# A change to a kernel

A Trainium2 kernel in raw Bass. Each change is traced through the code before it is run; then its result is given, and at the end why.

## The inputs

From the reference program:

~~~python
kernel_name = 'mk_recurrent_d2_jaxref_r8_05c400'
~~~

The reference program's inputs, by name, type and shape:

~~~text
L0_attn_X: float32 [4, 1024, 128]
L0_attn_W_qkv: float32 [128, 3072]
L0_attn_W_out: float32 [1024, 128]
L0_ffn_router_w: float32 [8, 128]
L0_ffn_w_fc: float32 [8, 512, 128]
L0_ffn_w_proj: float32 [8, 128, 512]
L0_ffn_shared_fc: float32 [512, 128]
L0_ffn_shared_proj: float32 [128, 512]
L1_attn_dt: float32 [64]
L1_attn_A: float32 [64]
L1_attn_Bmat: float32 [128, 64]
L1_attn_C: float32 [64, 128]
L1_attn_D: float32 [128]
L1_attn_norm_w: float32 [128]
L1_ffn_w_gate: float32 [352, 128]
L1_ffn_w_up: float32 [352, 128]
L1_ffn_w_down: float32 [128, 352]
~~~

## The kernel

This version passes the check below. Parts that the changes do not touch are left out, as marked.

~~~python
import concourse.bass as bass
from concourse import mybir
from contextlib import ExitStack
F32 = mybir.dt.float32
F32R = mybir.dt.float32r
U32 = mybir.dt.uint32
ALU = mybir.AluOpType
ACT = mybir.ActivationFunctionType
AX = mybir.AxisListType
B, T, D = 4, 1024, 128
NT = B * T
P = 128
TILES = NT // P
TPB = T // P
CH = 512
NCH = NT // CH
H, DH = 16, 64
PAIRS = H // 2
# ... lines 19 to 25 stand in the diff
IB = [(0, 128), (128, 128), (256, 96)]
# ... lines 27 to 29 left out
def attention_early(nc, ctx, g):
    sb, pb, sem = g.scope(ctx)
    g.qkv = sb("qkv_raw", [P, PAIRS, 3, 2 * DH], F32)
    g.wout = sb("wout_raw", [P, PAIRS, D], F32)
    g.w_hi = sb("w_hi", [P, 2, 2 * DH], F32R)
    g.w_lo = sb("w_lo", [P, 2, 2 * DH], F32R)
    g.wv_hi = sb("wv_hi", [P, PAIRS, 2 * DH], F32R)
    g.wv_lo = sb("wv_lo", [P, PAIRS, 2 * DH], F32R)
    g.wo = [sb(f"wo{i}", [P, D], F32) for i in range(2)]
# ... lines 39 to 44 stand in the diff
    g.V = [sb(f"V{p}", [P, TPB, 2 * DH], F32) for p in range(2)]
    g.attn_w_in = sem("attn_w_in")
# ... lines 47 to 50 left out
def rest_of_w_qkv(nc, g, src):
    nc.gpsimd.tensor_tensor(g.w_lo[:, :, :].rearrange("p c d -> p (c d)"), src,
                            g.w_hi[:, :, :].rearrange("p c d -> p (c d)").bitcast(F32), ALU.subtract).then_inc(g.wlo_staged, 1)
def layer0_norm_and_router(nc, ctx, g):
    sb, pb, sem = g.scope(ctx)
    x_tok = g.x_tok[:, :].rearrange("p (n d) -> p n d", d=D)
# ... lines 57 to 74 left out
    before = sb("before", [P, P], F32)
    ones = sb("ln_ones", [P, P], F32)
# ... lines 77 to 83 stand in the diff
    fills = sb("fills", [P, E], F32)
    ends = sb("ends", [P, E], F32)
# ... lines 86 to 93 left out
    ps_lg = [pb(f"ps_lg{i}", [P, TPB * E]) for i in range(2)]
# ... lines 95 to 102 stand in the diff
    rstd_done = sem("rstd_done")
    xn_done = sem("xn_done")
    xt_ready = sem("xt_ready")
    hi_done = sem("hi_done")
    lo_done = sem("lo_done")
# ... lines 108 to 117 left out
    def cols(b):
        return slice(b * T, (b + 1) * T)
    with nc.Block() as block:
        @block.sync
        def _(sp):
            for b in range(B):
                sp.dma_start(x_tok[:, tiles(b), :], g.inp["X"][b].rearrange("(n p) d -> p n d", p=P)).then_inc(x_in[b], 16)
                if b == 0:
                    for dst, src in ((g.ident, "ident_d"), (rw_raw, "router_wT"), (iota8, "iota8_d"), (before, "before_d"),
                                     (tile_no, "tile_no_d"), (row_no, "row_no_d")):
                        sp.dma_start(dst[:, :], g.inp[src]).then_inc(consts_in, 16)
                    sp.dma_start(carry[:, :, :], g.inp["carry_d"]).then_inc(consts_in, 16)
# ... lines 130 to 140 stand in the diff
            pool.wait_ge(mh_done, 1)
            for b in range(B):
                pool.wait_ge(var_done, b + 1)
# ... lines 144 to 153 stand in the diff
            nc.gpsimd.memset(g.probs[:, :, :, :], 0.0).then_inc(g.preset, 1)
# ... lines 155 to 157 left out
            pool.sem_inc(g.add_done, ADD0 - 1)
# ... lines 159 to 162 left out
        def _(act):
# ... lines 164 to 170 stand in the diff
            nc.scalar.activation(g.w_hi[:, :, :], g.qkv[:, 0, 0:2, :], ACT.Copy).then_inc(g.w_staged, 1)
            act.wait_ge(gap_done, B)
            nc.scalar.activation(ratio[:, :], gap[:, :], ACT.Exp).then_inc(ratio_done, 1)
        @block.vector
        def _(v):
# ... lines 176 to 198 left out
            def low(b):
                v.wait_ge(hi_done, b + 1)
                nc.vector.tensor_tensor(g.xl[:, cols(b)], ps_t[b % 2][:, :], g.xh[:, cols(b)].bitcast(F32), ALU.subtract).then_inc(lo_done, 1)
# ... lines 202 to 271 left out
        def _(pe):
# ... lines 273 to 300 left out
            pe.wait_ge(picks_done, B)
# ... lines 302 to 305 left out
def expert_tiles(nc, ctx, g, routed):
    sb, pb, sem = g.scope(ctx)
# ... lines 308 to 338 stand in the diff
    ps_o = [pb(f"{tag}ps_o{i}", [P, CH]) for i in range(NO)]
# ... lines 340 to 349 stand in the diff
    hi_done = sem(tag + "hi_done")
    lo_done = sem(tag + "lo_done")
    down_done = sem(tag + "down_done")
    o_done = sem(tag + "o_done")
    y_ready = sem(tag + "y_ready")
# ... lines 355 to 366 stand in the diff
        gate_done = sem("gate_done")
    def is_int(i, value):
        return isinstance(i, int) and i == value
# ... lines 370 to 378 stand in the diff
        return near(i, q, NB)
    def turns(eng, body):
        body(0)
        if LAST > 1:
# ... lines 383 to 402 stand in the diff
                pe.wait_ge(x_in[s], i * 16 + 16)
# ... lines 404 to 419 stand in the diff
                    xh, xl = x_hi[s % NX][:, :], x_lo[s % NX][:, :]
# ... lines 421 to 427 left out
                nc.tensor.matmul(z, wl[:, w], xh, start=False, stop=True).then_inc(z_ready, 1)
# ... lines 429 to 440 stand in the diff
                nc.tensor.matmul(o, wh[:, w], h_hi[:, q % NH, :], start=j == 0, stop=False)
                nc.tensor.matmul(o, wl[:, w], h_hi[:, q % NH, :], start=False, stop=False)
                nc.tensor.matmul(o, wh[:, w], h_lo[:, q % NH, :], start=False, stop=j == FT - 1).then_inc(down_done, 1)
            def token_rows(i, s):
                pe.wait_ge(o_done, NO + i * NS + s + 1)
                pe.wait_ge(y_done, i * NS + s + 1)
# ... lines 447 to 454 stand in the diff
                        tokens(*tile(i, s + 1))
                    if blk(i, q - LAG):
# ... lines 457 to 489 stand in the diff
            def relu(i, q):
                act.wait_ge(z_ready, i * NB + q + 1)
                act.wait_ge(sq_done, i * NB + q + 1)
                nc.scalar.activation(r[:, q % NZ, :], ps_z[q % NZ][:, :], ACT.Relu).then_inc(relu_done, 1)
            def high(i, q):
                act.wait_ge(sq_done, NZ + i * NB + q + 1)
                act.wait_ge(down_done, i * NB + q + 1)
                nc.scalar.activation(h_hi[:, q % NH, :], r2[:, q % NH, :], ACT.Copy).then_inc(hi_done, 1)
            def result(i, s):
                act.wait_ge(down_done, NH + (i * NS + s + 1) * FT)
                if routed:
                    act.wait_ge(y_ready, i * NS + s + 1)
                    dst = oT[s % NO][:, :]
# ... lines 503 to 650 stand in the diff
    KT = T // P
# ... lines 652 to 657 stand in the diff
    P0 = 2
    PRESETS = 6
    HEADS = [slice(x * DH, (x + 1) * DH) for x in range(2)]
    qkv, wout, w_hi, w_lo, wv_hi, wv_lo, wo = g.qkv, g.wout, g.w_hi, g.w_lo, g.wv_hi, g.wv_lo, g.wo
    probs, psum_k, mask, ones, ones_r, mxw, V = g.probs, g.psum_k, g.mask, g.ones, g.ones_r, g.mxw, g.V
    w_in, preset, w_staged, wlo_staged, add_done = g.attn_w_in, g.preset, g.w_staged, g.wlo_staged, g.add_done
# ... lines 664 to 670 left out
    raw = sb("attn_raw", [P, CH], F32)
# ... lines 672 to 678 stand in the diff
    ps_v = pb("ps_v", [P, CH])
    ps_x = pb("ps_x", [P, CH])
# ... lines 681 to 693 left out
    picked = sem("picked")
# ... lines 695 to 700 stand in the diff
    LIST = [name for names in VISIT for name in names]
    FIRST = ["K0", "Q0", "K1", "V0", "V1", "Q1", "V2", "max0", "V3"]
    FIRST_MAX = {"Q0": range(0, 4), "K1": range(4, KT)}
    LAST = ["out0", "den1", "out1"]
# ... lines 705 to 737 left out
    with nc.Block() as block:
        @block.sync
# ... lines 740 to 745 stand in the diff
                n = i * 2
                sp.wait_ge(v_ready, n * 2 + 1)
                move(1)
# ... lines 749 to 756 stand in the diff
                names = FIRST if n is None else LAST if n is N else LIST
# ... lines 758 to 908 left out
        def _(act):
# ... lines 910 to 914 left out
            def read(n, name, par):
# ... lines 916 to 918 left out
                if name[0] in "KQ":
                    nc.scalar.activation((k_hi if name[0] == "K" else q_hi)[par][:, chunk(name)], ps_x[:, :], ACT.Copy).then_inc(hi_done, 1)
                elif name[0] == "V":
                    two = int(name[1]) + (0 if n is None else 2 - 2 * par)
                    rows = V_next[:, two * 2:two * 2 + 2, :].rearrange("p t d -> p (t d)")
                    if n is not None and two == 0:
                        act.wait_ge(v_moved[1], n // 2 * 16 + 16)
# ... lines 926 to 931 stand in the diff
            act.wait_ge(preset, PRESETS)
            nc.scalar.activation(warm[:, :], ones[:, 0:1], ACT.Exp)
            act.sem_inc(p_done, P0)
            for name in FIRST:
                read(None, name, 0)
                if name == "V2":
                    nc.scalar.activation(w_hi[:, :, :], qkv[:, 1, 0:2, :], ACT.Copy).then_inc(w_staged, 1)
            for n, par in pairs(act):
                for t in range(STEPS):
# ... lines 941 to 953 left out
                    if p == VISITS // 2:
                        act.wait_ge(attn_done, n * 2 + 2)
# ... lines 956 to 961 stand in the diff
            read(N, "den1", 0)
        @block.gpsimd
        def _(pool):
# ... lines 965 to 981 stand in the diff
# ... lines 982 to 995 left out
        def _(v):
# ... lines 997 to 1005 left out
            def low(n, name, par):
                hi, lo = (k_hi, k_lo) if name[0] == "K" else (q_hi, q_lo)
                v.wait_ge(hi_done, rounded(n, name))
                nc.vector.tensor_tensor(lo[par][:, chunk(name)], ps_x[:, :], hi[par][:, chunk(name)].bitcast(F32), ALU.subtract).then_inc(xv_done, 1)
            def shifts(n, name):
                hf = int(name[3])
                v.wait_ge(x_ready, nth(n, name))
                nc.vector.tensor_tensor(shift[hf][:, :].rearrange("p (j q) -> p j q", j=4),
                                        ps_x[:, 0:P].unsqueeze(1).to_broadcast([P, 4, P]),
                                        mask[:, :].unsqueeze(2).to_broadcast([P, 4, P]), ALU.mult).then_inc(shift_done, 1)
                v.wait_ge(shift_done, 1 if n is None else n * 2 + (2 if hf else 3))
                v.sem_inc(xv_done, 1)
            def inverse(n, hf, part):
                cols = slice(part * P, (part + 1) * P)
                v.wait_ge(xa_done, reads(n, f"den{hf}"))
# ... lines 1021 to 1026 stand in the diff
                v.wait_ge(raw_done, k)
                nc.vector.tensor_tensor(attn[:, :], raw[:, :], rden[:, :], ALU.mult).then_inc(attn_done, 1)
            def add_out(n, name):
                pair = (n + N - 1) % N
# ... lines 1031 to 1037 stand in the diff
                if name[0] in "KQ":
                    low(None, name, 0)
# ... lines 1040 to 1045 left out
            for n, par in pairs(v):
# ... lines 1047 to 1069 left out
                step(9)
# ... lines 1071 to 1076 stand in the diff
                step(13)
# ... lines 1078 to 1114 left out
def layer1(nc, ctx, g):
    sb, pb, sem = g.scope(ctx)
# ... lines 1117 to 1121 left out
    LAST = NCH - 1
# ... lines 1123 to 1172 left out
    ps_x = ps_a[:, 0:CH]
# ... lines 1174 to 1177 left out
    x_in = [sem(f"x1_in{b}") for b in range(B)]
    c_in = sem("l1_consts_in")
    w_in = sem("l1_weights_in")
# ... lines 1181 to 1194 left out
    y_ready = sem("y_ready")
    y_done = sem("y_done")
# ... lines 1197 to 1217 left out
    o_done = sem("o_done")
    stored = sem("stored")
    def rows(b):
        return slice(b * TPB, (b + 1) * TPB)
    def blocks(ap):
        return ap.rearrange("p (n k) -> p n k", k=BLK)
# ... lines 1224 to 1233 left out
    def first(c):
# ... lines 1235 to 1248 left out
    with nc.Block() as block:
# ... lines 1250 to 1266 left out
        def _(pool):
# ... lines 1268 to 1314 left out
            def body(c):
                n = streams_before(c)
                if not first(c):
                    pool.wait_ge(hT_ready, c)
                for i, end in enumerate((A_END, 2 * QS if no_input(c) else B_END)):
                    pool.wait_ge(q_step, steps_before(c) + end)
                    scaled(hq[:, i * HT:(i + 1) * HT, :].rearrange("p t (n k) -> p (t n) k", k=BLK), q_h[i],
                           n + i).then_inc(hq_done, 1)
                    if i == 0 and not last(c):
                        hidden(c + 1, 0)
                        hidden(c + 1, 1)
                if not no_input(c):
                    quantised_input(c + 3, steps_before(c) + X_END, n + 2)
            chunks(body)(pool)
        @block.scalar
        def _(act):
# ... lines 1331 to 1334 left out
            def weights():
                act.wait_ge(wT_ready, 1)
                for k in range(2):
                    nc.scalar.activation(wT_gu[:, k * INNER:(k + 1) * INNER], ps_c[:, k * CH:k * CH + INNER], ACT.Copy)
                for j, (lo, n) in enumerate(IB):
                    ins = nc.scalar.activation(wT_dn[0:n, j, :], ps_d[0:n, j * P:(j + 1) * P], ACT.Copy)
                ins.then_inc(wT_done, 1)
# ... lines 1342 to 1364 left out
            def gate(c):
                act.wait_ge(dn_ready, c + 1)
                if not first(c):
                    act.wait_ge(pr2_done, c)
                nc.scalar.activation(g1[:, :], ps_x, ACT.Silu).then_inc(g1_done, 1)
# ... lines 1370 to 1395 left out
            def body(c):
                if not first(c):
                    gate(c - 1)
                if not no_hidden(c):
                    input_T(c + 2)
                if first(c):
                    recurrence(0)
                if not no_result(c):
                    finish(c - 2)
                act.wait_ge(hT_ready, c + 1)
                for j, (lo, n) in enumerate(IB):
                    ins = nc.scalar.activation(hqT[0:n, j, :], ps_h[j][0:n, :], ACT.Copy)
                ins.then_inc(hT_done, 1)
                if not no_hidden(c):
                    gate_up(c + 2)
                if first(c):
                    recurrence(1)
# ... lines 1413 to 1417 left out
        def _(v):
# ... lines 1419 to 1436 left out
            def moments(b):
# ... lines 1438 to 1442 left out
                gate = g.gate[:, b * T:(b + 1) * T]
# ... lines 1444 to 1488 left out
            def body(c):
                hA, hB = ((h[:, bass.ds(c % 2, 1), i * HT:(i + 1) * HT, :].rearrange("p a t (n k) -> p (a t n) k", k=BLK),
                           *(a[:] for a in q_h[i])) for i in range(2))
                v.wait_ge(h_done, c * TC + HT)
                if not first(c):
                    v.wait_ge(hq_done, 2 * c - 1)
                quantise(nc, v, q_step, steps_before(c), [hA])
                if not no_result(c):
                    gated(c - 2)
                v.wait_ge(h_done, c * TC + TC)
                if not first(c):
                    v.wait_ge(hq_done, 2 * c)
                if no_input(c):
                    quantise(nc, v, q_step, steps_before(c) + QS, [hB])
                else:
                    v.wait_ge(xq_done, c + 3)
                    quantise(nc, v, q_step, steps_before(c) + QS, [hB, (input_rows(c + 3), *(a[:] for a in q_x))])
                if first(c):
                    states_of(1)
# ... lines 1508 to 1520 left out
        def _(pe):
# ... lines 1522 to 1528 left out
            def weights():
                pe.wait_ge(wq_done, 2)
                pe.wait_ge(ud_done, 1)
                for k in range(2):
                    for j, (lo, n) in enumerate(IB):
                        nc.tensor.transpose(ps_c[:, k * CH + lo:k * CH + lo + n], wq_gu[0:n, 3 * k + j, :], g.ident[0:n, 0:n])
                for j, (lo, n) in enumerate(IB):
                    ins = nc.tensor.transpose(ps_d[0:n, j * P:(j + 1) * P], wq_dn[:, lo:lo + n], g.ident[:, :])
                ins.then_inc(wT_ready, 1)
            def state_inputs(b):
# ... lines 1539 to 1550 left out
                for k in range(HALF):
                    cols = slice(k * CH, (k + 1) * CH)
# ... lines 1553 to 1567 left out
            def token_rows(c):
                pe.wait_ge(pr2_done, c + 1)
                for t in range(TC):
                    o = ps_o[:, t * P:(t + 1) * P]
                    nc.tensor.matmul(o, pr2[:, t * P:(t + 1) * P], g.ident[:, :], start=True, stop=False)
                    ins = nc.tensor.matmul(o, g.ident[:, :], x1[:, bass.ds(c * TC + t, 1), :].rearrange("p a d -> p (a d)"), start=False, stop=True)
                ins.then_inc(o_ready, 1)
# ... lines 1575 to 1597 left out
            def body(c):
# ... lines 1599 to 1633 left out
        def sb(name, shape, dt):
            return ctx.enter_context(nc.sbuf_tensor(name, shape, dt))
        def pb(name, shape):
            return ctx.enter_context(nc.psum_tensor(name, shape, F32))
        def sem(name):
            return ctx.enter_context(nc.semaphore(name))
        return sb, pb, sem
def program(nc, args, out):
# ... lines 1642 to 1649 stand in the diff
        g.x_tok = sb("x_tok", [P, NT], F32)
        g.gate = g.x_tok
# ... lines 1652 to 1671 left out
def layouts(np, a):
    c = np.ascontiguousarray
    def both(fc, proj):
        n = fc.shape[0]
        up = fc.transpose(0, 2, 1)
        dn = proj.transpose(0, 2, 1).reshape(n, FT, P, D).transpose(0, 2, 1, 3).reshape(n, P, FF)
        return c(np.concatenate([up, dn], axis=2).reshape(n * P, 2 * FF))
# ... lines 1679 to 1684 stand in the diff
    return {
# ... lines 1686 to 1694 left out
        "shared_d": both(a["L0_ffn_shared_fc"][None], a["L0_ffn_shared_proj"][None]),
# ... lines 1696 to 1701 stand in the diff
        "C_d": c(np.concatenate([a["L1_attn_C"]] * 2)),
# ... lines 1703 to 1721 left out
~~~

## The check

Each version is built for the chip and then run in the instruction-level simulator with its race detector on. The run must end, and the outputs must be finite and agree with the reference within bounds. A version can fail by a data race, a semaphore race, a deadlock, NaN or inf, wrong values, a read of memory that it has not written, or a refusal by the build. The simulator fills memory that was never written with NaN and refuses most reads of bytes that still belong to an earlier tile.

## Change 1, to the kernel above

~~~diff
--- before.py
+++ after.py
@@ -19,7 +19,8 @@
 RING = 8
 ADD0 = 8
 E, FF = 8, 512
-ROUTED = -(-(2 * NT // CH + E - 1) // 4) * 4
+ROUTED = 2 * NT // CH + E - 1
+ROW = D + 1
 FT = FF // P
 S = 64
 INNER = 352
@@ -39,6 +40,7 @@
     g.probs = sb("probs", [P, RING, 2, CH], F32)
     g.psum_k = [sb(f"psum_k{h}", [P, 2, CH], F32) for h in range(2)]
     g.mask = sb("mask", [P, 4], F32)
+    g.place = sb("place", [P, 2, TILES], U32)
     g.ones = sb("ones", [P, DH], F32)
     g.ones_r = sb("ones_r", [P, P], F32R)
     g.mxw = sb("mxw", [P, 2, DH], F32)
@@ -77,7 +79,6 @@
     carry = sb("carry", [P, E, TILES], F32)
     tile_no = sb("tile_no", [P, ROUTED], F32)
     row_no = sb("row_no", [P, 1], F32)
-    zeros = sb("zeros", [P, ROUTED * CH * D // P // 4], F32)
     in_tile = sb("in_tile", [P, E, TILES], F32)
     up_to = sb("up_to", [P, E, TILES], F32)
     count = sb("count", [P, E], U32)
@@ -95,8 +96,7 @@
     ps_n = [pb(f"ps_n{i}", [P, TILES * E]) for i in range(2)]
     x_in = [sem(f"x_in{b}") for b in range(B)]
     consts_in = sem("consts_in")
-    zeros_done = sem("zeros_done")
-    zeroed = sem("zeroed")
+    blank = sem("blank")
     mh_done = sem("mh_done")
     stats_done = sem("stats_done")
     var_done = sem("var_done")
@@ -130,11 +130,11 @@
             sp.dma_start(g.qkv[:, :, :, :], g.inp["qkv_d"]).then_inc(g.attn_w_in, 16)
             sp.dma_start(g.wout[:, :, :], g.inp["wout_d"]).then_inc(g.attn_w_in, 16)
             sp.dma_start(g.mask[:, :], g.inp["mask_d"]).then_inc(g.attn_w_in, 16)
-            sp.wait_ge(zeros_done, 1)
-            rows = g.rows[:, :].rearrange("(k p n) d -> k p (n d)", k=4, p=P)
+            sp.dma_start(g.place[:, :, :], g.inp["place_d"]).then_inc(g.attn_w_in, 16)
+            rows, blank_rows = (t.rearrange("(k p n) d -> k p (n d)", k=4, p=P) for t in (g.rows, g.inp["blank_d"]))
             for k in range(4):
-                sp.dma_start(rows[k], zeros[:, :]).then_inc(zeroed, 16)
-            sp.wait_ge(zeroed, 64)
+                sp.dma_start(rows[k], blank_rows[k]).then_inc(blank, 16)
+            sp.wait_ge(blank, 64)
         @block.gpsimd
         def _(pool):
             nc.gpsimd.memset(mhalf[:, :], -0.5).then_inc(mh_done, 1)
@@ -144,10 +144,8 @@
                 nc.gpsimd.tensor_tensor(rstd[:, b, :], var_eps[:, b, :], mhalf[:, :], ALU.pow).then_inc(rstd_done, 1)
                 if b == 0:
                     nc.gpsimd.memset(ones[:, :], 1.0).then_inc(mh_done, 1)
-                    nc.gpsimd.memset(zeros[:, :], 0.0).then_inc(zeros_done, 1)
             pool.wait_ge(rstd_done, B)
             pool.wait_ge(mh_done, 2)
-            pool.wait_ge(zeros_done, 1)
             nc.gpsimd.memset(g.ones_r[:, :].bitcast(F32), 1.0).then_inc(g.preset, 1)
             nc.gpsimd.memset(g.mxw[:, :, :], 0.0).then_inc(g.preset, 1)
             nc.gpsimd.memset(g.V[1][:, TPB - 2:TPB, :], 0.0).then_inc(g.preset, 1)
@@ -164,7 +162,7 @@
             for b in range(B):
                 act.wait_ge(xt_ready, b + 1)
                 nc.scalar.activation(g.xh[:, cols(b)], ps_t[b % 2][:, :], ACT.Copy).then_inc(hi_done, 1)
-            act.wait_ge(g.attn_w_in, 48)
+            act.wait_ge(g.attn_w_in, 64)
             nc.scalar.activation(g.wo[0][:, :], g.wout[:, 0, :], ACT.Copy)
             nc.scalar.activation(g.wo[1][:, :], g.wout[:, 1, :], ACT.Copy)
             nc.scalar.activation(g.wv_hi[:, :, :], g.qkv[:, :, 2, :], ACT.Copy)
@@ -308,31 +306,37 @@
     tag = "r_" if routed else "s_"
     NTI = ROUTED if routed else NCH
     NS = 4
-    NI = NTI // NS
+    NI = -(-NTI // NS)
     NB = NS * FT
     LAST = NI - 1
+    NTL = NTI - LAST * NS
+    NBL = NTL * FT
     LAG = 5
     SPLIT = 2
     NZ = 4
     NH = 8
     NO = 2
-    NW = 2 if routed else 1
+    NW = NS if routed else 1
     NX = 2
     r = sb(tag + "relu", [P, NZ, CH], F32)
     r2 = sb(tag + "relu2", [P, NH, CH], F32)
     h_hi = sb(tag + "h_hi", [P, NH, CH], F32R)
     h_lo = sb(tag + "h_lo", [P, NH, CH], F32R)
-    w_raw = [sb(f"{tag}w_raw{s}", [P, 2 * FF], F32) for s in range(NS if routed else 1)]
-    w_hi = [sb(f"{tag}w_hi{s}", [P, 2 * FF], F32R) for s in range(NW)]
-    w_lo = [sb(f"{tag}w_lo{s}", [P, 2 * FF], F32R) for s in range(NW)]
     if routed:
+        w = [sb(f"{tag}w{s}", [P, 4 * FF], F32R) for s in range(NS)]
+        w_hi = [t[:, 0:2 * FF] for t in w]
+        w_lo = [t[:, 2 * FF:4 * FF] for t in w]
         w_row = [sb(f"{tag}w_row{s}", [P, 1], U32) for s in range(NS)]
-        x_raw = [sb(f"{tag}x_raw{s}", [P, CH // P, D], F32) for s in range(NS)]
+        x_raw = [sb(f"{tag}x_raw{s}", [P, CH // P, ROW], F32) for s in range(NS)]
         x_hi = [sb(f"{tag}x_hi{s}", [P, CH], F32R) for s in range(NX)]
         x_lo = [sb(f"{tag}x_lo{s}", [P, CH], F32R) for s in range(NX)]
         oT = [sb(f"{tag}oT{s}", [P, CH], F32) for s in range(NO)]
         y_row = [sb(f"{tag}y_row{s}", [P, CH // P, D], F32) for s in range(NS)]
+        y_at = [sb(f"{tag}y_at{s}", [P, CH // P, 1], U32) for s in range(NS)]
     else:
+        w_raw = sb("s_w_raw", [P, 2 * FF], F32)
+        w_hi = [sb("s_w_hi", [P, 2 * FF], F32R)]
+        w_lo = [sb("s_w_lo", [P, 2 * FF], F32R)]
         oT_all = sb("s_oT", [P, NT], F32)
         y = [sb(f"y{k}", [P, TILES, D], F32) for k in range(2)]
     ps_z = [pb(f"{tag}ps_z{i}", [P, CH]) for i in range(NZ)]
@@ -340,10 +344,6 @@
     ps_2 = pb(tag + "ps_2", [P, 2 * CH])
     ps_x, ps_y = ps_2[:, 0:CH], ps_2[:, CH:2 * CH]
     w_in = [sem(f"{tag}w_in{s}") for s in range(NS if routed else 1)]
-    uphi_done = sem(tag + "uphi_done")
-    dnhi_done = sem(tag + "dnhi_done")
-    uplo_done = sem(tag + "uplo_done")
-    dnlo_done = sem(tag + "dnlo_done")
     z_ready = sem(tag + "z_ready")
     relu_done = sem(tag + "relu_done")
     sq_done = sem(tag + "sq_done")
@@ -355,12 +355,18 @@
     if routed:
         x_in = [sem(f"x_in{s}") for s in range(NS)]
         row_done = sem("row_done")
+        at_done = sem("at_done")
+        places_begun = sem("places_begun")
+        store_begun = sem("store_begun")
+        weights_begun = sem("weights_begun")
         xt_ready = sem("xt_ready")
         xhi_done = sem("xhi_done")
         xlo_done = sem("xlo_done")
         y_done = sem("y_done")
         y_out = [sem(f"y_out{s}") for s in range(NS)]
     else:
+        whi_done = sem("s_whi_done")
+        wlo_done = sem("s_wlo_done")
         y_in = [[sem(f"y_in{b}{k}") for k in range(2)] for b in range(B)]
         sum_step = sem("sum_step")
         sum_done = sem("sum_done")
@@ -370,9 +376,11 @@
     def near(i, k, n):
         if k < 0:
             return None if is_int(i, 0) else (i - 1, k + n)
-        if k >= n:
-            return None if is_int(i, LAST) else (i + 1, k - n)
-        return i, k
+        if is_int(i, LAST):
+            return (i, k) if k < n * NTL // NS else None
+        return (i, k) if k < n else (i + 1, k - n)
+    def blocks(i):
+        return range(NBL if is_int(i, LAST) else NB)
     def tile(i, s):
         return near(i, s, NS)
     def blk(i, q):
@@ -383,20 +391,33 @@
             with eng.Fori(1, LAST) as i:
                 body(i)
         body(LAST)
+    def batch_at(i, s):
+        t = i * NS + s
+        return t // 2 - 2 if t % 2 == 0 and t >= 4 else None
     with nc.Block() as block:
         @block.sync
         def _(sp):
             if not routed:
-                sp.dma_start(w_raw[0][:, :], g.inp["shared_d"]).then_inc(w_in[0], 16)
+                sp.dma_start(w_raw[:, :], g.inp["shared_d"]).then_inc(w_in[0], 16)
+                for b in range(B):
+                    for k in range(2):
+                        first = k * NT + b * T
+                        sp.dma_start(y[k][:, b * TPB:(b + 1) * TPB, :],
+                                     g.results[first:first + T, :].rearrange("(n p) d -> p n d", p=P)).then_inc(y_in[b][k], 16)
                 return
             def load(i, s):
                 sp.dma_start(x_raw[s][:, :, :], g.rows[bass.ds((i * NS + s) * CH, CH), :].rearrange("(n p) d -> p n d", p=P)).then_inc(x_in[s], 16)
+            def reload(i, s):
+                sp.wait_ge(xt_ready, (i - 1) * NS + s + 1)
+                sp.wait_ge(at_done, (i - 1) * NS + s + 1)
+                load(i, s)
             for s in range(NS):
                 load(0, s)
-            with sp.Fori(1, NI) as i:
+            with sp.Fori(1, LAST) as i:
                 for s in range(NS):
-                    sp.wait_ge(xt_ready, (i - 1) * NS + s + 1)
-                    load(i, s)
+                    reload(i, s)
+            for s in range(NTL):
+                reload(LAST, s)
         @block.tensor
         def _(pe):
             def tokens(i, s):
@@ -404,16 +425,16 @@
                 if not (is_int(i, 0) and s == 0):
                     pe.wait_ge(xlo_done, i * NS + s)
                 for t in range(CH // P):
-                    ins = nc.tensor.transpose(ps_x[:, t * P:(t + 1) * P], x_raw[s][:, t, :], g.ident[:, :])
+                    ins = nc.tensor.transpose(ps_x[:, t * P:(t + 1) * P], x_raw[s][:, t, 0:D], g.ident[:, :])
                 ins.then_inc(xt_ready, 1)
             def up(i, q):
                 s, j = divmod(q, FT)
                 if j == 0:
                     if routed:
                         pe.wait_ge(xlo_done, i * NS + s + 1)
-                        pe.wait_ge(uplo_done, i * NS + s + 1)
+                        pe.wait_ge(w_in[s], i * 16 + 16)
                     elif is_int(i, 0) and s == 0:
-                        pe.wait_ge(uplo_done, 1)
+                        pe.wait_ge(wlo_done, 1)
                 pe.wait_ge(relu_done, i * NB + q + 1)
                 w = slice(j * P, (j + 1) * P)
                 if routed:
@@ -429,12 +450,8 @@
             def down(i, q):
                 s, j = divmod(q, FT)
                 if j == 0:
-                    if routed:
-                        pe.wait_ge(dnlo_done, i * NS + s + 1)
-                    elif is_int(i, 0) and s == 0:
-                        pe.wait_ge(dnlo_done, 1)
                     pe.wait_ge(o_done, i * NS + s + 1)
-                pe.wait_ge(lo_done, NH + i * NB + q + 1)
+                pe.wait_ge(lo_done, i * NB + q + 1)
                 w = slice(FF + j * P, FF + (j + 1) * P)
                 wh, wl = w_hi[s % NW], w_lo[s % NW]
                 o = ps_o[s % NO][:, :]
@@ -447,8 +464,15 @@
                 for t in range(CH // P):
                     ins = nc.tensor.transpose(ps_y[:, t * P:(t + 1) * P], oT[s % NO][:, t * P:(t + 1) * P], g.ident[:, :])
                 ins.then_inc(y_ready, 1)
+            def shared_rows(b):
+                pe.wait_ge(o_done, NO + 2 * b + 2)
+                if b:
+                    pe.wait_ge(sum_step, b)
+                for t in range(TPB):
+                    ins = nc.tensor.transpose(ps_2[:, t * P:(t + 1) * P], oT_all[:, b * T + t * P:b * T + (t + 1) * P], g.ident[:, :])
+                ins.then_inc(y_ready, 1)
             def body(i):
-                for q in range(NB):
+                for q in blocks(i):
                     s, j = divmod(q, FT)
                     up(i, q)
                     if routed and j == 0 and tile(i, s + 1):
@@ -457,33 +481,23 @@
                         down(*blk(i, q - LAG))
                     if routed and j == 0 and tile(i, s - 3):
                         token_rows(*tile(i, s - 3))
+                    if not routed and j == 0 and batch_at(i, s) is not None:
+                        shared_rows(batch_at(i, s))
             pe.sem_inc(down_done, NH)
             pe.sem_inc(y_ready, NO)
             if routed:
                 tokens(0, 0)
             turns(pe, body)
-            for q in range(NB - LAG, NB):
+            for q in range(NBL - LAG, NBL):
                 down(LAST, q)
             if routed:
-                for s in range(NS - 3, NS):
+                for s in range(NTL - 3, NTL):
                     token_rows(LAST, s)
                 return
-            for b in range(B):
-                pe.wait_ge(o_done, NO + 2 * b + 2)
-                if b:
-                    pe.wait_ge(sum_step, b)
-                for t in range(TPB):
-                    ins = nc.tensor.transpose(ps_2[:, t * P:(t + 1) * P], oT_all[:, b * T + t * P:b * T + (t + 1) * P], g.ident[:, :])
-                ins.then_inc(y_ready, 1)
+            for b in range(2, B):
+                shared_rows(b)
         @block.scalar
         def _(act):
-            def weights(i, s, part):
-                cols = slice(part * FF, (part + 1) * FF)
-                if part == 0:
-                    act.wait_ge(w_in[s], i * 16 + 16)
-                elif not (is_int(i, 0) and s < NW):
-                    act.wait_ge(down_done, NH + (i * NS + s - NW + 1) * FT)
-                nc.scalar.activation(w_hi[s % NW][:, cols], w_raw[s][:, cols], ACT.Copy).then_inc((uphi_done, dnhi_done)[part], 1)
             def tokens(i, s):
                 act.wait_ge(xt_ready, i * NS + s + 1)
                 nc.scalar.activation(x_hi[s % NX][:, :], ps_x, ACT.Copy).then_inc(xhi_done, 1)
@@ -503,148 +517,138 @@
                 else:
                     dst = oT_all[:, bass.ds((i * NS + s) * CH, CH)]
                 nc.scalar.activation(dst, ps_o[s % NO][:, :], ACT.Copy).then_inc(o_done, 1)
-            def store(i, s):
-                act.wait_ge(y_done, i * NS + s + 2)
-                act.dma_start(g.results[bass.ds((i * NS + s) * CH, CH), :].rearrange("(n p) d -> p n d", p=P), y_row[s][:, :, :]).then_inc(y_out[s], 16)
+            def token_rows(i, s):
+                act.wait_ge(y_ready, NO + i * NS + s + 1)
+                if not is_int(i, 0):
+                    act.wait_ge(y_out[s], i * 64)
+                nc.scalar.activation(y_row[s][:, :, :].rearrange("p t d -> p (t d)"), ps_y, ACT.Copy).then_inc(y_done, 1)
+            def gate(b):
+                act.wait_ge(sum_done, b + 1)
+                rows = g.gate[:, b * TPB * D:(b + 1) * TPB * D]
+                nc.scalar.activation(rows, rows, ACT.Silu).then_inc(gate_done, 1)
             def body(i):
-                for q in range(NB):
+                for q in blocks(i):
                     s, j = divmod(q, FT)
                     relu(i, q)
                     if blk(i, q - SPLIT):
                         high(*blk(i, q - SPLIT))
                     if routed and j == 0 and tile(i, s + 1):
                         tokens(*tile(i, s + 1))
-                    if routed and j == 1 and tile(i, s + 1):
-                        weights(*tile(i, s + 1), 0)
-                    if routed and j == 2:
-                        if not (is_int(i, 0) and s == 0):
-                            weights(i, s, 1)
-                        if tile(i, s - 3):
-                            store(*tile(i, s - 3))
+                    if routed and j == 1 and tile(i, s - 3):
+                        token_rows(*tile(i, s - 3))
                     if j == 3 and tile(i, s - 2):
                         result(*tile(i, s - 2))
             act.sem_inc(relu_done, NZ)
             act.sem_inc(o_done, NO)
             if routed:
+                act.sem_inc(y_done, 1)
                 tokens(0, 0)
-            weights(0, 0, 0)
-            weights(0, 0, 1)
+            else:
+                act.wait_ge(w_in[0], 16)
+                nc.scalar.activation(w_hi[0][:, :], w_raw[:, :], ACT.Copy).then_inc(whi_done, 1)
             turns(act, body)
-            for q in range(NB - SPLIT, NB):
+            for q in range(NBL - SPLIT, NBL):
                 high(LAST, q)
-            for s in range(NS - 2, NS):
+            for s in range(NTL - 2, NTL):
                 result(LAST, s)
             if routed:
-                for s in range(NS - 3, NS):
-                    store(LAST, s)
-                for s in range(NS):
-                    act.wait_ge(y_out[s], 16 * NI)
+                for s in range(NTL - 3, NTL):
+                    token_rows(LAST, s)
                 return
             for b in range(B):
-                act.wait_ge(sum_done, b + 1)
-                rows = g.gate[:, b * TPB * D:(b + 1) * TPB * D]
-                nc.scalar.activation(rows, rows, ACT.Silu).then_inc(gate_done, 1)
+                gate(b)
         @block.gpsimd
         def _(pool):
             if not routed:
-                for b in range(B):
-                    for k in range(2):
-                        for t in range(b * TPB, (b + 1) * TPB):
-                            nc.gpsimd.indirect_dma_start(y[k][:, t, :], None, g.results[:, :],
-                                                         bass.IndirectOffsetOnAxis(ap=g.pos[:, k, t:t + 1], axis=0)).then_inc(y_in[b][k], 16)
                 return
             def weight_rows(i, s):
                 if not is_int(i, 0):
-                    pool.wait_ge(dnlo_done, (i - 1) * NS + s + 1)
+                    pool.wait_ge(down_done, NH + ((i - 1) * NS + s + 1) * FT)
                 nc.gpsimd.tensor_copy(w_row[s][:, :], g.tile_w[:, bass.ds(i * NS + s, 1)]).then_inc(row_done, 1)
             def weights(s):
-                nc.gpsimd.indirect_dma_start(w_raw[s][:, :], None, g.inp["experts_d"],
+                nc.gpsimd.indirect_dma_start(w[s][:, :].bitcast(F32), None, g.w_split[:, :],
                                              bass.IndirectOffsetOnAxis(ap=w_row[s][:, 0:1], axis=0)).then_inc(w_in[s], 16)
-            def body(i):
-                for q in range(NB):
-                    s, j = divmod(q, FT)
+            def places(i, s):
+                pool.wait_ge(x_in[s], i * 16 + 16)
+                if not is_int(i, 0):
+                    pool.wait_ge(y_out[s], i * 64)
+                pool.sem_inc(places_begun, 1)
+                nc.gpsimd.tensor_copy(y_at[s][:, :, :], x_raw[s][:, :, D:ROW].bitcast(U32)).then_inc(at_done, 1)
+            def store(i, s):
+                pool.wait_ge(at_done, i * NS + s + 1)
+                pool.wait_ge(y_done, i * NS + s + 2)
+                pool.sem_inc(store_begun, 1)
+                for t in range(CH // P):
+                    nc.gpsimd.indirect_dma_start(g.results[:, :], bass.IndirectOffsetOnAxis(ap=y_at[s][:, t, 0:1], axis=0),
+                                                 y_row[s][:, t, :], None).then_inc(y_out[s], 16)
+            def turn(i):
+                for s in range(NTL if is_int(i, LAST) else NS):
                     ahead = tile(i, s + NS - 1)
-                    if j == 2 and ahead:
+                    if ahead:
+                        weight_rows(*ahead)
                         pool.wait_ge(row_done, ahead[0] * NS + ahead[1] + 1)
-                    pool.wait_ge(relu_done, NZ + i * NB + q + 1)
-                    pool.wait_ge(lo_done, i * NB + q + 1)
-                    nc.gpsimd.tensor_tensor(r2[:, q % NH, :], r[:, q % NZ, :], r[:, q % NZ, :], ALU.mult).then_inc(sq_done, 1)
-                    if j == 1 and ahead:
-                        weight_rows(*ahead)
-                    if j == 2 and ahead:
+                        pool.sem_inc(weights_begun, 1)
                         weights(ahead[1])
-            pool.sem_inc(sq_done, NZ)
+                    if tile(i, s - 3):
+                        store(*tile(i, s - 3))
+                    places(i, s)
             for s in range(NS - 1):
                 weight_rows(0, s)
             pool.wait_ge(row_done, NS - 1)
             for s in range(NS - 1):
                 weights(s)
-            turns(pool, body)
+            turns(pool, turn)
+            for s in range(NTL - 3, NTL):
+                store(LAST, s)
+            for s in range(NS):
+                pool.wait_ge(y_out[s], 64 * (NI if s < NTL else LAST))
         @block.vector
         def _(v):
-            def rest(i, s, part):
-                cols = slice(part * FF, (part + 1) * FF)
-                v.wait_ge((uphi_done, dnhi_done)[part], i * NS + s + 1)
-                nc.vector.tensor_tensor(w_lo[s % NW][:, cols], w_raw[s][:, cols], w_hi[s % NW][:, cols].bitcast(F32),
-                                        ALU.subtract).then_inc((uplo_done, dnlo_done)[part], 1)
             def tokens(i, s):
                 v.wait_ge(xhi_done, i * NS + s + 1)
                 nc.vector.tensor_tensor(x_lo[s % NX][:, :], ps_x, x_hi[s % NX][:, :].bitcast(F32), ALU.subtract).then_inc(xlo_done, 1)
             def square(i, q):
                 v.wait_ge(relu_done, NZ + i * NB + q + 1)
-                v.wait_ge(lo_done, i * NB + q + 1)
                 nc.vector.tensor_tensor(r2[:, q % NH, :], r[:, q % NZ, :], r[:, q % NZ, :], ALU.mult).then_inc(sq_done, 1)
             def low(i, q):
                 v.wait_ge(hi_done, i * NB + q + 1)
                 nc.vector.tensor_tensor(h_lo[:, q % NH, :], r2[:, q % NH, :], h_hi[:, q % NH, :].bitcast(F32), ALU.subtract).then_inc(lo_done, 1)
-            def token_rows(i, s):
-                v.wait_ge(y_ready, NO + i * NS + s + 1)
-                if not is_int(i, 0):
-                    v.wait_ge(y_out[s], i * 16)
-                nc.vector.tensor_copy(y_row[s][:, :, :].rearrange("p t d -> p (t d)"), ps_y).then_inc(y_done, 1)
-            def body(i):
-                for q in range(NB):
-                    s, j = divmod(q, FT)
-                    if not routed:
-                        square(i, q)
-                    if blk(i, q - SPLIT):
-                        low(*blk(i, q - SPLIT))
-                    if not routed:
-                        continue
-                    if j == 0 and tile(i, s + 1):
-                        tokens(*tile(i, s + 1))
-                    if j == 1 and tile(i, s + 1):
-                        rest(*tile(i, s + 1), 0)
-                    if j == 1 and tile(i, s - 3):
-                        token_rows(*tile(i, s - 3))
-                    if j == 2 and not (is_int(i, 0) and s == 0):
-                        rest(i, s, 1)
-            v.sem_inc(lo_done, NH)
-            if routed:
-                v.sem_inc(y_done, 1)
-                tokens(0, 0)
-            else:
-                v.sem_inc(sq_done, NZ)
-            rest(0, 0, 0)
-            rest(0, 0, 1)
-            turns(v, body)
-            for q in range(NB - SPLIT, NB):
-                low(LAST, q)
-            if routed:
-                for s in range(NS - 3, NS):
-                    token_rows(LAST, s)
-                return
             gate = g.gate[:, :].rearrange("p (t d) -> p t d", d=D)
-            for b in range(B):
+            def weighted(b):
                 v.wait_ge(y_ready, NO + b + 1)
                 for k in range(2):
-                    v.wait_ge(y_in[b][k], TPB * 16)
+                    v.wait_ge(y_in[b][k], 16)
                     for t in range(b * TPB, (b + 1) * TPB):
                         other = ps_2[:, t % TPB * P:(t % TPB + 1) * P] if k == 0 else gate[:, t, :]
                         ins = nc.vector.scalar_tensor_tensor(gate[:, t, :], y[k][:, t, :], g.weight[:, k, t:t + 1], other, ALU.mult, ALU.add)
                     ins.then_inc((sum_step, sum_done)[k], 1)
                     if k == 0:
                         v.wait_ge(sum_step, b + 1)
+            def body(i):
+                for q in blocks(i):
+                    s, j = divmod(q, FT)
+                    square(i, q)
+                    if blk(i, q - SPLIT):
+                        low(*blk(i, q - SPLIT))
+                    if not routed:
+                        if j == 0 and batch_at(i, s) is not None:
+                            weighted(batch_at(i, s))
+                        continue
+                    if j == 0 and tile(i, s + 1):
+                        tokens(*tile(i, s + 1))
+            v.sem_inc(sq_done, NZ)
+            if routed:
+                tokens(0, 0)
+            else:
+                v.wait_ge(whi_done, 1)
+                nc.vector.tensor_tensor(w_lo[0][:, :], w_raw[:, :], w_hi[0][:, :].bitcast(F32), ALU.subtract).then_inc(wlo_done, 1)
+            turns(v, body)
+            for q in range(NBL - SPLIT, NBL):
+                low(LAST, q)
+            if routed:
+                return
+            for b in range(2, B):
+                weighted(b)
 def layer0_attention(nc, ctx, g):
     sb, pb, sem = g.scope(ctx)
     N = B * PAIRS
@@ -652,6 +656,8 @@
     STEPS = 2 * KT
     VISITS = STEPS // 2
     SCALE = DH ** -0.5
+    QW = 2 * FF * E // N
+    QUARTERS = 2 * FF // QW
     EARLY = 3
     PARTS = 4
     ADDS = KT - 1
@@ -672,7 +678,10 @@
     attn = sb("attn", [P, CH], F32)
     mxh = sb("mxh", [P, 2, 4, 2], F32)
     warm = sb("warm", [P, 1], F32)
-    x_rows = sb("x_rows", [P, D], F32)
+    x_rows = sb("x_rows", [P, 2, ROW], F32)
+    we = sb("we_raw", [P, QW], F32)
+    we_hi = sb("we_hi", [P, QW], F32R)
+    we_lo = sb("we_lo", [P, QW], F32R)
     at_rows = sb("at_rows", [P, 2, 1], U32)
     ps_s = [pb(f"ps_s{i}", [P, 2, CH]) for i in range(2)]
     ps_m = pb("ps_m", [P, 2, CH])
@@ -695,6 +704,10 @@
     scattered = sem("scattered")
     attn_done = sem("attn_done")
     xs_in = sem("xs_in")
+    we_in = sem("we_in")
+    we_hi_done = sem("we_hi_done")
+    we_lo_done = sem("we_lo_done")
+    we_out = sem("we_out")
     v_moved = [sem(f"v_moved{p}") for p in range(2)]
     VISIT = [("out0", "K0"), ("den1", "Q0"), ("max1", "V0"), ("K1",), ("out1",), ("den0", "Q1"), ("max0", "V1"), ()]
     LATE = ("K1", "out1")
@@ -740,6 +753,14 @@
         def _(sp):
             def move(p):
                 sp.dma_start(V[p][:, :, :], V_next[:, :, p * 2 * DH:(p + 1) * 2 * DH]).then_inc(v_moved[p], 16)
+            def expert_part(n):
+                rows, col = bass.ds(n // QUARTERS * P, P), n % QUARTERS * QW
+                sp.wait_ge(we_lo_done, n + 1)
+                sp.dma_start(g.w_split[rows, bass.ds(col, QW)], we_hi[:, :].bitcast(F32)).then_inc(we_out, 16)
+                sp.dma_start(g.w_split[rows, bass.ds(col + 2 * FF, QW)], we_lo[:, :].bitcast(F32)).then_inc(we_out, 16)
+            def load_part(n):
+                sp.dma_start(we[:, :], g.inp["experts_d"][bass.ds(n // QUARTERS * P, P), bass.ds(n % QUARTERS * QW, QW)]).then_inc(we_in, 16)
+            load_part(0)
             sp.wait_ge(xa_done, AHEAD["a"])
             move(0)
             with sp.Fori(0, N // 2) as i:
@@ -749,8 +770,15 @@
                 batch = bass.ds((n + 2) // PAIRS % B * T, T)
                 sp.dma_start(xs_hi[:, :].bitcast(F32), g.xh[:, batch].bitcast(F32)).then_inc(xs_in, 16)
                 sp.dma_start(xs_lo[:, :].bitcast(F32), g.xl[:, batch].bitcast(F32)).then_inc(xs_in, 16)
+                expert_part(n)
+                load_part(n + 1)
+                expert_part(n + 1)
+                load_part((n + 2) % N)
                 sp.wait_ge(xa_done, reads(n + 1, "V1"))
                 move(0)
+            sp.wait_ge(we_in, (N + 1) * 16)
+            sp.wait_ge(we_out, N * 32)
+            sp.wait_ge(v_moved[0], (N // 2 + 1) * 16)
         @block.tensor
         def _(pe):
             def bank_free(n, name):
@@ -926,6 +954,11 @@
                     nc.scalar.activation(rows, ps_x[:, :], ACT.Copy).then_inc(xa_done, 1)
                 else:
                     nc.scalar.activation(den[:, :], ps_x[:, :], ACT.Copy).then_inc(xa_done, 1)
+            def expert_part(n):
+                act.wait_ge(we_in, n * 16 + 16)
+                if not (isinstance(n, int) and n == 0):
+                    act.wait_ge(we_out, n * 32)
+                nc.scalar.activation(we_hi[:, :], we[:, :], ACT.Copy).then_inc(we_hi_done, 1)
             def keep_values(k):
                 act.wait_ge(v_ready, k)
                 nc.scalar.activation(raw[:, :], ps_v[:, :], ACT.Copy).then_inc(raw_done, 1)
@@ -956,6 +989,8 @@
                         keep_values(n * 2 + 2)
                     for name in VISIT[p][1:]:
                         read(n, name, 1 - par)
+                    if p == VISITS // 2:
+                        expert_part(n)
                     if p == VISITS - 1:
                         stage(n, par)
             keep_values(N * 2 + 1)
@@ -965,17 +1000,18 @@
             pool.wait_ge(w_staged, 2)
             rest_of_w_qkv(nc, g, qkv[:, 1, 0:2, :].rearrange("p c d -> p (c d)"))
             def pick(n):
-                nc.gpsimd.tensor_copy(x_rows[:, :], g.x_tok[:, bass.ds(n * D, D)]).then_inc(picked, 1)
+                nc.gpsimd.tensor_copy(x_rows[:, :, 0:D], g.x_tok[:, bass.ds(n * D, D)].unsqueeze(1).to_broadcast([P, 2, D])).then_inc(picked, 1)
+                nc.gpsimd.tensor_copy(x_rows[:, :, D:ROW].bitcast(U32), g.place[:, :, bass.ds(n, 1)]).then_inc(picked, 1)
                 nc.gpsimd.tensor_copy(at_rows[:, :, :], g.pos[:, :, bass.ds(n, 1)]).then_inc(picked, 1)
             def scatter(k):
                 nc.gpsimd.indirect_dma_start(g.rows[:, :], bass.IndirectOffsetOnAxis(ap=at_rows[:, k, 0:1], axis=0),
-                                             x_rows[:, :], None).then_inc(scattered, 16)
+                                             x_rows[:, k, :], None).then_inc(scattered, 16)
             pick(0)
             for n, par in pairs(pool):
                 for t in range(STEPS):
                     hf, kt = divmod(t, KT)
                     if t == 1:
-                        pool.wait_ge(picked, n * 2 + 2)
+                        pool.wait_ge(picked, n * 3 + 3)
                     if kt == 1:
                         pool.wait_ge(x_ready, nth(n, "den1") if hf else nth(n, "den0") - len(LIST))
                     if kt:
@@ -1021,6 +1057,9 @@
                 ins = nc.vector.reciprocal(rden[:, cols], den[:, cols])
                 if part == PARTS - 1:
                     ins.then_inc(rden_done, 1)
+            def expert_part(n):
+                v.wait_ge(we_hi_done, n + 1)
+                nc.vector.tensor_tensor(we_lo[:, :], we[:, :], we_hi[:, :].bitcast(F32), ALU.subtract).then_inc(we_lo_done, 1)
             def normalise(n, hf):
                 k = n * 2 + (1 if hf else 2)
                 v.wait_ge(rden_done, k)
@@ -1031,7 +1070,7 @@
                 v.wait_ge(x_ready, nth(n, name))
                 tok = bass.ds(pair // PAIRS * T + int(name[3]) * CH, CH)
                 nc.vector.tensor_tensor(g.sT[:, tok], ps_x[:, :], g.sT[:, tok], ALU.add).then_inc(xv_done, 1)
-            v.wait_ge(w_in, 48)
+            v.wait_ge(w_in, 64)
             v.wait_ge(preset, PRESETS)
             nc.vector.memset(attn[:, :], 0.0).then_inc(attn_done, 1)
             for name in FIRST:
@@ -1071,6 +1110,7 @@
                 add_out(n, "out1")
                 step(10)
                 step(11)
+                expert_part(n)
                 inverse(n, 0, 0)
                 step(12)
                 low(n, "Q1", nxt)
@@ -1642,8 +1682,9 @@
     g = Shared(nc)
     g.inp = args
     g.out = out
-    g.rows = nc.dram_tensor("rows", (ROUTED * CH, D), F32, kind="Internal").ap()
-    g.results = nc.dram_tensor("results", (ROUTED * CH, D), F32, kind="Internal").ap()
+    g.rows = nc.dram_tensor("rows", (ROUTED * CH, ROW), F32, kind="Internal").ap()
+    g.w_split = nc.dram_tensor("w_split", (E * P, 4 * FF), F32, kind="Internal").ap()
+    g.results = nc.dram_tensor("results", (2 * NT + ROUTED * CH, D), F32, kind="Internal").ap()
     with ExitStack() as ctx:
         sb, pb, sem = g.scope(ctx)
         g.ident = sb("ident", [P, P], F32)
@@ -1679,6 +1720,8 @@
     wq = a["L0_attn_W_qkv"].reshape(D, PAIRS, 2 * DH, 3)
     carry = np.ones((P, E, TILES), np.float32)
     carry[:, :, 0] = 0.0
+    blank = np.zeros((ROUTED * CH, ROW), np.uint32)
+    blank[:, D] = 2 * NT + np.arange(ROUTED * CH)
     mask = np.zeros((2, DH, 4), np.float32)
     for j in range(4):
         mask[:, j, j] = -1.0
@@ -1696,6 +1739,8 @@
         "qkv_d": c(wq.transpose(0, 1, 3, 2)),
         "wout_d": c(a["L0_attn_W_out"].reshape(PAIRS, P, D).transpose(1, 0, 2)),
         "mask_d": c(mask.reshape(P, 4)),
+        "place_d": c(np.arange(2 * NT, dtype=np.uint32).reshape(2, TILES, P).transpose(2, 0, 1)),
+        "blank_d": blank.view(np.float32),
         "dt_d": c(np.tile(a["L1_attn_dt"], 2).reshape(P, 1)),
         "A_d": c(np.tile(a["L1_attn_A"], 2).reshape(P, 1)),
         "Bmat_d": c(a["L1_attn_Bmat"]),
~~~

### Trace

1. The diff in order.
- `ROUTED` 24→23, new `ROW`=129. `g.place` [P,2,32] U32 is new.
- Layer0: `zeros`, `zeros_done`, `zeroed` go; `blank_d` is copied DRAM to DRAM under `blank`; `place_d` is a fourth `attn_w_in` DMA, so waits go 48→64.
- `expert_tiles`: ragged last turn (`NTL`, `NBL`), `w` holds hi and lo, gather from `w_split`, `y_at`, `places`, indirect `store`. Squares move to vector, `ps_y` reads to scalar, and the `NH` preset of `lo_done` goes.
- Shared: plain `y` loads; `shared_rows` and `weighted` of batches 0 and 1 move inside turn 1.
- Attention: the `we*` split pipeline, wider `x_rows`, `picked` 2→3 per pair.
- DRAM shapes and layouts.

2. Sizes. 2·4096/512+7 = 23. The sum of ceil(count/512) is at most floor((8192+8·511)/512) = 23, so every list fits. 23·512 = 11776 = 4·128·23, so the `(k p n) d` rearrange is exact. Blank places run 8192..19967, and `results` has 8192+11776 = 19968 rows: in bounds and unique.

3. Places. `place_d` gives k·4096 + t·128 + p at [p,k,t]. `x_tok` holds token t·128+p, and the shared load reads `results[k*NT + b*T ...]` with `(n p) d`. All three agree. Does pool read `g.place` before its DMA lands? Pool waits `w_staged` 2; the first increment follows scalar's `g.attn_w_in, 64`. That orders it. The U32 copy moves values below 2^24, exact.

4. Turn arithmetic, routed: NI=6, LAST=5, NTL=3, NBL=12. `near(5,k,4)` admits k<3, `near(5,k,16)` admits k<12. At i=4, pool's ahead gives (4,3),(5,0),(5,1),(5,2); at i=5 none. PE row transposes: inside turn 5 (4,1),(4,2),(4,3), then 0..2. Scalar results: inside (4,2),(4,3),(5,0), then 1,2. Each tile appears once. Slot parity survives because 20 is even.

5. Was the removed `lo_done` wait in `square` needed? `square(q)` overwrites `r2[q%8]`, last read by high and low of q-8. `relu_done(q)` follows `z_ready(q)`; PE issued `up(q)` after `down(q-6)`, hence after `down(q-8)`, which waited `lo_done` q-8+1. `low(q-8)` waited its `hi_done`. Both readers are finished.

6. Presets: `lo_done` starts at 0 and `down` now waits `i*NB+q+1`, consistent. `sq_done` preset 4 is by vector in both modes. `h_lo[q%8]` writes follow `hi_done(q)`, behind `down_done` q+1 with preset 8, meaning `down(q-8)` is done.

7. Weights. Tile t=4i+s overwrites `w[s]` after `down_done >= 8+(t-3)*4`, which is tile t-4's last down. PE waits `w_in[s] >= 16i+16` before `up`, and down follows on the same queue. `w_row[s]` is rewritten under the same wait, after its gather finished. Row waits: 3 at the start, then t+1; matched.

8. Can pool block the others? At step t it gathers t+3, needing down of t-1, finished by PE at q=4t+4 (tile t+1), whose weights were issued at step t-2. Then it stores t-3, whose PE transpose sits in tile t at j==0. `places(t)` needs `y_out[s] >= 64i`: that store went out at step t-1. SP reload of t needs `at_done` and `xt_ready` of t-4. No cycle.

9. `y_row`. Scalar rewrites it after `y_out[s] >= 64i`, four DMAs of 16 each. Only earlier stores can have incremented by then, since the next store needs this `y_done`. Final waits: s<3 need 384, s=3 needs 320; six and five stores. Correct.

10. Tail. result(22) waits `y_ready` 23 = 2+21, met by transpose 20. That needs `o_done` for tile 20 (done in turn 5) and `y_done` 21 (tile 19, at s=2, j=1). Transpose 21 waits `y_done` 22 from scalar's rows of 20, which follow result(22), and result(22) needs only transpose 20. It drains.

11. `x_raw` has a second reader, pool. `reload` waits both `xt_ready` and `at_done` at t-3, covering both. Transposes read only `0:D`, keeping index bits out of the arithmetic. `ps_y` sharing: PE waits `y_done >= t+1` with preset 1, so scalar has read tile t-1.

12. Shared: batches 0 and 1 at t=4 and t=6. PE needs `o_done` 4 and 6: results 1 and 3, at tiles 3 and 5, j==3. `weighted(0)` comes at vector's t=4 after `square` and `low`, and PE gets there with lows already complete. Batch 1 needs `sum_step` 1 from tile 4. `ps_2` has one writer/reader pair ordered by `y_ready` and `sum_step`; the gate read at k=1 follows `sum_step`. The y loads have one semaphore each, waiting 16.

13. The split: QW=256, 4 quarters, 32 parts. Scalar waits `we_in` 16(n+1) and `we_out` 32n, vector waits `we_hi_done`, SP waits `we_lo_done`. `we` is reloaded only after vector's read; `we_hi`/`we_lo` are rewritten only after both stores. Loads total 1+32 = 33, awaited as `(N+1)*16`; the extra load wraps to part 0. `move(0)` totals 17, awaited.

14. Does SP's new wait stall attention? Scalar reaches part n mid-pair, vector after step 11, before V1's visit in the odd pair. `move(1)` and the xs loads come before the wait; part n+1 needs a load that was issued after part n. Nothing up to step 11 needs the later `move(0)` of that iteration. No circle in the printed lines.

15. Layout of `w_split`: hi at col, lo at col+1024, matching `t[:, 0:2*FF]` and the second half. F32R tiles filled through `.bitcast(F32)` hold values already rounded by scalar and vector writes.

16. Picks: three increments per pair, wait `3n+3`. The reuse waits on `scattered` and the guard for the last pick are in left-out lines; the scatter count stays 32 per pair.

17. Space: expert weights 16+8+8 KiB before, 32 KiB after. Attention grows by 3072+520+256 bytes; its total cannot be formed. No GpSimd operand is in PSUM, and scalar reads `ps_y` legally.

18. Weighing: no fault found. The riskiest new access is the rewrite of `w[s]` by a gather while PE may still read it; `pool.wait_ge(down_done, NH + ((i - 1) * NS + s + 1) * FT)` closes it. Residual risk is attention's SBUF space and unseen lines. The forecast is a pass.

Verdict before the run: it passes the check (chance of passing: 80 in 100).

### Result

The version passed the check. It also gave the right result on a Trainium2 chip.

## Why change 1 passed

A near version failed with a data race:

~~~text
RaceCondition: Single-core race (core 0)
WRITE(results) without proper synchronization with prior op WRITE(results) that updates y_out0 to 144, but this WRITE only waited on y_out0 >= 128. Both are SDMA packets (numbered per (queue, engine) ring, over the whole run, in the order their producers registered them): prior is packets on SWDGE queue 0 (qPoolDynamic) engines 0,1,2,3,4,5,6,7,8,9,10,11,12,13,14,15 (#111 on engine 0); current is packets on SWDGE queue 0 (qPoolDynamic) engines 0,1,2,3,4,5,6,7,8,9,10,11,12,13,14,15 (#112 on engine 0): the two DMAs spray these bytes over their engines differently (or the simulator does not know w [cut]
[cut]
~~~

From that version to this one (the hunks that bear on the fault; 2 others are left out):

~~~diff
--- before.py
+++ after.py
@@ -134,9 +132,8 @@
             sp.dma_start(g.mask[:, :], g.inp["mask_d"]).then_inc(g.attn_w_in, 16)
             sp.dma_start(g.place[:, :, :], g.inp["place_d"]).then_inc(g.attn_w_in, 16)
-            sp.wait_ge(zeros_done, 1)
-            rows = g.rows[:, :].rearrange("(k p n) d -> k p (n d)", k=4, p=P)
+            rows, blank_rows = (t.rearrange("(k p n) d -> k p (n d)", k=4, p=P) for t in (g.rows, g.inp["blank_d"]))
             for k in range(4):
-                sp.dma_start(rows[k], zeros[:, :]).then_inc(zeroed, 16)
-            sp.wait_ge(zeroed, 64)
+                sp.dma_start(rows[k], blank_rows[k]).then_inc(blank, 16)
+            sp.wait_ge(blank, 64)
         @block.gpsimd
         def _(pool):
@@ -148,8 +145,6 @@
                 if b == 0:
                     nc.gpsimd.memset(ones[:, :], 1.0).then_inc(mh_done, 1)
-                    nc.gpsimd.memset(zeros[:, :], 0.0).then_inc(zeros_done, 1)
             pool.wait_ge(rstd_done, B)
             pool.wait_ge(mh_done, 2)
-            pool.wait_ge(zeros_done, 1)
             nc.gpsimd.memset(g.ones_r[:, :].bitcast(F32), 1.0).then_inc(g.preset, 1)
             nc.gpsimd.memset(g.mxw[:, :, :], 0.0).then_inc(g.preset, 1)
@@ -407,5 +402,5 @@
                 for b in range(B):
                     for k in range(2):
-                        first = 1 + k * NT + b * T
+                        first = k * NT + b * T
                         sp.dma_start(y[k][:, b * TPB:(b + 1) * TPB, :],
                                      g.results[first:first + T, :].rearrange("(n p) d -> p n d", p=P)).then_inc(y_in[b][k], 16)
@@ -1690,5 +1685,5 @@
     g.rows = nc.dram_tensor("rows", (ROUTED * CH, ROW), F32, kind="Internal").ap()
     g.w_split = nc.dram_tensor("w_split", (E * P, 4 * FF), F32, kind="Internal").ap()
-    g.results = nc.dram_tensor("results", (1 + 2 * NT, D), F32, kind="Internal").ap()
+    g.results = nc.dram_tensor("results", (2 * NT + ROUTED * CH, D), F32, kind="Internal").ap()
     with ExitStack() as ctx:
         sb, pb, sem = g.scope(ctx)
@@ -1726,4 +1721,6 @@
     carry = np.ones((P, E, TILES), np.float32)
     carry[:, :, 0] = 0.0
+    blank = np.zeros((ROUTED * CH, ROW), np.uint32)
+    blank[:, D] = 2 * NT + np.arange(ROUTED * CH)
     mask = np.zeros((2, DH, 4), np.float32)
     for j in range(4):
@@ -1743,5 +1740,6 @@
         "wout_d": c(a["L0_attn_W_out"].reshape(PAIRS, P, D).transpose(1, 0, 2)),
         "mask_d": c(mask.reshape(P, 4)),
-        "place_d": c(1 + np.arange(2 * NT, dtype=np.uint32).reshape(2, TILES, P).transpose(2, 0, 1)),
+        "place_d": c(np.arange(2 * NT, dtype=np.uint32).reshape(2, TILES, P).transpose(2, 0, 1)),
+        "blank_d": blank.view(np.float32),
         "dt_d": c(np.tile(a["L1_attn_dt"], 2).reshape(P, 1)),
         "A_d": c(np.tile(a["L1_attn_A"], 2).reshape(P, 1)),
~~~

The place that could most easily have broken is `store`: its four `indirect_dma_start` calls into `g.results` follow one another with no wait between them. They are safe only if no two write the same row. Unfilled rows of `g.rows` are stored too. Their place comes from `blank[:, D] = 2 * NT + np.arange(ROUTED * CH)`: rows 8192 to 19967, each once, inside the 19968 rows of `results`. Routed rows carry 0 to 8191, each once.

The near version filled `g.rows` from `zeros`, so every blank row carried place 0. Row 0 of its `1 + 2 * NT` rows was a dump, and real places began at 1. Its message matches. For slot 0 at i = 2, `places` had waited for `y_out[s]` at 64·2 = 128. The first store raises it to 144, and the second has waited only for 128. Likely these are the t = 0 and t = 1 stores of tile 8, both writing row 0. The message gives neither tile nor row.

The deciding rule fits the message and is in the Trainium skill's page on DMA bandwidth and descriptors: being on one queue does not order two DMAs that write the same bytes; the page's cure is to wait on the first DMA's completion semaphore before issuing the second. That page also wants scatter indices unique within one DMA. The dump row was not read by the `y` loads, so harm from it on a chip is doubtful and not run.

The trace in hindsight. The forecast was right. Step 2 decided it: "Blank places run 8192..19967", "in bounds and unique", recounted as 8192 + 11776 = 19968 rows. It did not say why uniqueness matters, namely that the four stores of a tile have no wait between them. Step 18 instead named the rewrite of `w[s]` as the riskiest access; its wait holds, but the near run broke elsewhere. Steps 14 and 16 rest partly on left-out attention lines, and step 17 leaves attention's space total open. The build and the run settle that the space suffices and that the `we*` pipeline and the last pick do not hang in the simulator or on the chip run.

To carry over. When padding rows are scattered along with real ones by DMAs with no wait between them, check that the padding indices are unique across all those DMAs and in bounds, even where nobody reads the rows.
